# A change to a kernel

A Trainium2 kernel in Tile for eight cores. Each change is traced through the code before it is run; then its result is given, and at the end why.

## The inputs

From the reference program:

~~~python
kernel_name = 'mk_seq_preln_d1_jaxref_r4_b9e82a'
~~~

The reference program's inputs, by name, type and shape, before any split over the cores:

~~~text
L0_attn_qz: bfloat16 [4, 1024, 256]
L0_attn_ternary_factor_u: bfloat16 [1024, 256]
L0_attn_ternary_factor_v: bfloat16 [1024, 256]
L0_ffn_wq: bfloat16 [256, 256]
L0_ffn_wk: bfloat16 [256, 256]
L0_ffn_wv: bfloat16 [256, 256]
L0_ffn_wo: bfloat16 [256, 256]
L0_ffn_w1: bfloat16 [256, 1024]
L0_ffn_w2: bfloat16 [1024, 256]
L0_ffn_w3: bfloat16 [256, 1024]
L0_ffn_attn_norm_w: bfloat16 [256]
L0_ffn_ff_norm_w: bfloat16 [256]
L0_ffn_moe_norm_w: bfloat16 [256]
L0_ffn_router_w: bfloat16 [256, 8]
L0_ffn_ew1: bfloat16 [8, 256, 256]
L0_ffn_ew2: bfloat16 [8, 256, 256]
L0_ffn_ew3: bfloat16 [8, 256, 256]
~~~

## The kernel

This version passes the check below. Parts that the changes do not touch are left out, as marked.

~~~python
import ml_dtypes
import numpy as np
import concourse.bass as bass
from concourse import mybir
from concourse.replica_groups import get_cc_xor_peer_info
BF = mybir.dt.bfloat16
F32 = mybir.dt.float32
ACTF = mybir.ActivationFunctionType
OP = mybir.AluOpType
AX = mybir.AxisListType
EPS = 1e-5
NEG = -30000.0
SAFE = (75.0 / (0.25 * 256.0 * 1.03)) ** 2
def input_shard_spec():
    return {
        "L0_attn_qz": (("core_a", "core_b"), None, None),
        "L0_attn_ternary_factor_u": ("hbm", None),
        "L0_attn_ternary_factor_v": ("hbm", None),
    }
def _tables():
    kc = np.zeros((128, 1024), np.float32)
    qc = np.zeros((2, 128, 512), np.float32)
    for i in range(4):
        kc[32 * i + 16, :] = 1.0
        for j in range(4):
            kc[32 * i + 17 + j, 512 + 128 * j : 512 + 128 * (j + 1)] = 1.0
            qc[0, 32 * i + 17 + j, 128 * j : 128 * (j + 1)] = NEG
    mask = np.where(np.arange(128)[None, :] > np.arange(128)[:, None], NEG, 0.0)
    b16 = ml_dtypes.bfloat16
    return kc, qc.astype(b16), mask.astype(b16)
def kernel(tc, ins, outs):
    nc = tc.nc
    out = outs[0]
    x = ins["L0_attn_qz"]
    kc_np, qc_np, mask_np = _tables()
    kc_d = nc.inline_tensor(kc_np[:, 512:1024].astype(ml_dtypes.bfloat16), name="kconst")
    kb_d = nc.inline_tensor(np.ascontiguousarray(kc_np[:, 0:1]), name="kbias")
    qc_d = nc.inline_tensor(qc_np, name="qconst")
    mk_d = nc.inline_tensor(mask_np, name="cmask")
    bones_np = np.kron(np.eye(4), np.ones((32, 32))).astype(np.float32)
    bo_d = nc.inline_tensor(bones_np, name="blockones")
    id_d = nc.inline_tensor(np.eye(128, dtype=np.float32), name="identf32")
    from contextlib import ExitStack
    with ExitStack() as es:
        sb = es.enter_context(tc.sbuf_pool(name="sb", bufs=1))
# ... lines 46 to 48 left out
        def psF():
            return ps.tile([128, 1024], F32, name="F", tag="F", bufs=3)
        def psT():
            return ps.tile([128, 8, 128], BF, name="T", tag="F", bufs=3)
        def psT_f32():
            return ps.tile([128, 512], F32, name="Tf", tag="F", bufs=3)
        def psA():
            return ps.tile([128, 512], F32, name="A", tag="A", bufs=1)
        def psB():
            return ps.tile([128, 512], F32, name="B", tag="B", bufs=1)
        half = nc.sync.partition_id() % 2
        xl = sb.tile([128, 8, 256], BF, name="xl")
        xv = x[0].rearrange("(j two p) d -> two p j d", two=2, p=128)
        uf = sb.tile([128, 4, 256], BF, name="uf")
        vf = sb.tile([128, 4, 256], BF, name="vf")
# ... lines 64 to 68 left out
        recv = sb.tile([128, 8, 256], BF, name="recv")
        gath = sb.tile([128, 7, 4, 256], BF, name="gath")
        ident = sb.tile([128, 128], BF, name="ident")
        nc.vector.memset(ident[:], 0.0)
        nc.gpsimd.affine_select(out=ident[:], in_=ident[:], pattern=[[-1, 128]], compare_op=OP.not_equal,
                                fill=1.0, base=0, channel_multiplier=1)
        tri = sb.tile([128, 128], BF, name="tri")
# ... lines 76 to 78 left out
        mhalf = sb.tile([128, 4], F32, name="mhalf")
        nc.vector.memset(mhalf[:], -0.5)
        def rsqrt(o, i, scale, n):
            nc.gpsimd.tensor_scalar(o, i, scale, EPS, OP.mult, OP.add)
            nc.gpsimd.tensor_tensor(o, o, mhalf[:, 0:n], OP.pow)
        def ln_stats(src, mv):
            st = wk.tile([128, 6], F32, name="bn")
            nc.vector.bn_stats(out=st[:], in_=src)
            nc.vector.bn_aggr(out=mv, in_=st[:])
        def busy(n, out, lhsT, rhs):
            for _ in range(n):
                nc.tensor.matmul(out, lhsT=lhsT, rhs=rhs, start=True, stop=True)
        fTt = sb.tile([128, 2, 2, 512], BF, name="fTt", tag="r12")
        fT = {"u": fTt[:, 0, :, :], "v": fTt[:, 1, :, :]}
        z = sb.tile([128, 8, 256], BF, name="z", tag="r4")
        mv1 = sb.tile([128, 8, 2], F32, name="mv1")
        rs1 = sb.tile([128, 8], F32, name="rs1")
        nm1 = sb.tile([128, 8], F32, name="nm1")
        zT = sb.tile([128, 2, 1024], BF, name="zT", tag="r5")
        table = sb.tile([128, 1], F32, name="table")
        every = {mybir.EngineType.PE, mybir.EngineType.Activation, mybir.EngineType.DVE, mybir.EngineType.Pool}
        with tc.manual_schedule(engines=every):
# ... lines 101 to 117 left out
            for hh in range(2):
                sl = slice(4 * hh, 4 * hh + 4)
                nc.vector.scalar_tensor_tensor(out=nm1[:, sl], in0=mv1[:, sl, 0], scalar=-1.0, in1=rs1[:, sl],
                                               op0=OP.mult, op1=OP.mult)
                tp = psT()
                tps.append(tp)
                for i in range(4):
                    t = 4 * hh + i
                    if i % 2:
                        nc.scalar.activation(z[:, t, :], xl[:, t, :], ACTF.Identity, bias=nm1[:, t : t + 1],
                                             scale=rs1[:, t : t + 1])
                    else:
                        nc.vector.tensor_scalar(z[:, t, :], xl[:, t, :], mv1[:, t, 0:1], rs1[:, t : t + 1],
                                                OP.subtract, OP.mult)
                for i in range(4):
                    t = 4 * hh + i
# ... lines 134 to 138 left out
        def late(ins_):
            tc.add_manual_dep(ins_.ins, xd.ins.name,
                              mybir.DependencyInfo(mybir.DependencyClass.Sync, mybir.DependencyReason.DATA),
                              reason="weights after the tokens")
        def wload(name, k, n, t=None):
            if t is None:
                t = sb.tile([128, k, n], BF, name="w_" + name)
            late(nc.sync.dma_start(out=t[:, :, :], in_=ins["L0_ffn_" + name].rearrange("(k p) n -> p k n", p=128)))
            return t
        wqk = sb.tile([128, 2, 2, 256], BF, name="wqk", tag="r14")
        wq_r = wload("wq", 2, 256, wqk[:, 0, :, :])
# ... lines 150 to 152 left out
        kc = sb.tile([128, 512], BF, name="kc")
        late(nc.sync.dma_start(out=kc[:], in_=kc_d[:]))
        kb = sb.tile([128, 1], F32, name="kb")
        late(nc.sync.dma_start(out=kb[:], in_=kb_d[:]))
        qc = sb.tile([128, 512], BF, name="qc")
        late(nc.sync.dma_start(out=qc[:], in_=qc_d[bass.ds(half, 1)].rearrange("o p q -> (o p) q")))
        cmask = sb.tile([128, 128], BF, name="cmask")
        late(nc.sync.dma_start(out=cmask[:], in_=mk_d[:]))
        bones = sb.tile([128, 128], F32, name="bones")
        late(nc.sync.dma_start(out=bones[:], in_=bo_d[:]))
        identf = sb.tile([128, 128], F32, name="identf")
        late(nc.sync.dma_start(out=identf[:], in_=id_d[:]))
        wop = sb.tile([128, 4, 256], BF, name="wop")
        nc.gpsimd.memset(wop[:], 0.0)
        wo_v = ins["L0_ffn_wo"].rearrange("(g i d) n -> i d g n", g=4, i=4)
        for i in range(4):
            late(nc.sync.dma_start(out=wop[32 * i : 32 * i + 16, :, :], in_=wo_v[i]))
        nw = {}
        for nm in ("attn_norm_w", "ff_norm_w", "moe_norm_w"):
            t = sb.tile([128, 256], BF, name=nm)
            late(nc.sync.dma_start(out=t[:], in_=ins["L0_ffn_" + nm][:].partition_broadcast(128)))
            nw[nm] = t
        wqp = sb.tile([128, 2, 16, 32], BF, name="wqp")
        wkp = sb.tile([128, 2, 16, 32], BF, name="wkp")
        nc.gpsimd.memset(wqp[:], 0.0)
        nc.gpsimd.memset(wkp[:], 0.0)
        nc.gpsimd.tensor_copy(wqp[:, :, :, 0:16], wq_r.rearrange("p k (h d) -> p k h d", d=16))
        nc.gpsimd.tensor_copy(wkp[:, :, :, 0:16], wk_r.rearrange("p k (h d) -> p k h d", d=16))
        cnt = [0]
        def evict(o, i):
            cnt[0] += 1
            if cnt[0] % 2:
                nc.vector.tensor_copy(o, i)
            else:
                nc.scalar.copy(out=o, in_=i)
        UT = sb.tile([128, 4, 1024], BF, name="UT", tag="r1")
        VT = sb.tile([128, 4, 1024], BF, name="VT", tag="r2")
        Ut = sb.tile([128, 4, 8, 128], BF, name="Ut", tag="r3")
        Vt = sb.tile([128, 4, 8, 128], BF, name="Vt", tag="r9")
        def proj(dst, nm, hp, eng):
            F = psF()
            for n in range(2):
                for k in range(2):
                    nc.tensor.matmul(F[:, n * 512 : (n + 1) * 512], lhsT=fT[nm][:, k, hp * 128 : (hp + 1) * 128],
                                     rhs=zT[:, k, n * 512 : (n + 1) * 512], start=(k == 0), stop=(k == 1))
            if eng == "a":
                nc.scalar.copy(out=dst[:, hp, :], in_=F[:])
            else:
                nc.vector.tensor_copy(dst[:, hp, :], F[:])
        def projN(dst, nm, hp):
            F = psF()
            for t in range(8):
                for k in range(2):
                    nc.tensor.matmul(F[:, t * 128 : (t + 1) * 128], lhsT=zT[:, k, t * 128 : (t + 1) * 128],
                                     rhs=fT[nm][:, k, hp * 128 : (hp + 1) * 128], start=(k == 0), stop=(k == 1))
            nc.vector.tensor_copy(dst[:, hp, :, :].rearrange("p t r -> p (t r)"), F[:])
        def natT(dst, src, hp):
            nc.sync.dma_start_transpose(out=dst[:, hp, :, :], in_=src[:, hp, :])
        v1T = sb.tile([128, 4, 1024], BF, name="v1T", tag="r7")
        v2T = sb.tile([128, 4, 1024], BF, name="v2T", tag="r8")
        part1 = sb.tile([128, 1024], F32, name="part1", tag="r6")
# ... lines 214 to 219 left out
        live, sgT, acc, quad = {}, {}, {}, {}
        DIRECT = (6, 13, 20, 27, len(pairs) - 1)
        def do_F(p, j):
            hp, th, st, ti, pos = pairs[p]
            F = psF()
# ... lines 225 to 229 left out
            if j == 0:
                if p % 2 == 0:
                    quad[0] = sb.tile([128, 2, 2, 2, 512], BF, name="sg", tag="e%d" % (p // 2 % 3))
# ... lines 233 to 235 left out
            if j == 1 and p not in DIRECT:
                t = wk.tile([128, 2, 2, 4, 128], BF, name="sgT", tag="sgT", bufs=5)
# ... lines 238 to 240 left out
        def do_FT(p, j):
            hp, th, st, ti, pos = pairs[p]
            F = psF()
# ... lines 244 to 250 left out
            if j == 0:
                t = wk.tile([128, 2, 2, 512], BF, name="sgD", tag="sgT", bufs=5)
# ... lines 253 to 256 left out
        def do_v2(p):
            hp, th, st, ti, pos = pairs[p]
            if pos == 0:
                acc["v2"] = psA()
            A = acc["v2"]
            for j in range(2):
                for a in range(2):
                    nc.tensor.matmul(A[a * 64 : (a + 1) * 64, :], lhsT=Ut[:, hp, st + j, a * 64 : a * 64 + 64],
                                     rhs=live[p][:, j, a, :], start=(pos == 0 and j == 0), stop=(pos == 3 and j == 1))
            if pos == 3:
                nc.vector.tensor_copy(v2T[:, hp, th * 512 : (th + 1) * 512], A[:])
        def do_v1(p):
# ... lines 269 to 271 left out
            B = acc["v1"]
# ... lines 273 to 284 left out
        Gs = sb.tile([128, 8, 256], BF, name="Gs", tag="r10")
        xg = sb.tile([128, 8, 256], F32, name="xg", tag="r11")
        xr = xg
        x2 = sb.tile([128, 8, 256], F32, name="x2", tag="r1")
        def do_G(t0):
            G = ps.tile([128, 2, 256], F32, name="G", tag="F", bufs=3)
# ... lines 291 to 302 left out
        def send(src_q):
            for arm in tc.SwitchCoreId([mybir.EngineType.Pool]):
                pr = get_cc_xor_peer_info(arm.logical, 1, node_id_4=arm.node_id_4)
                cc.remote_dma(recv[:, 4 * (1 - src_q) : 4 * (1 - src_q) + 4, :], Gs[:, 4 * src_q : 4 * src_q + 4, :],
                              remote_sem=cc.sems[src_q], pid=pr.peer_pid, routing_id=pr.peer_routing_id,
                              dma_engine_mask=pr.peer_dma_mask)
        flag = sb.tile([128, 1], mybir.dt.int32, name="flag")
        gsum = sb.tile([128, 4], F32, name="gsum")
        gmx = sb.tile([128, 1], F32, name="gmx")
        def bound(st):
            if st < 2:
                for g in (2 * st, 2 * st + 1):
# ... lines 315 to 320 left out
                    gm = wk.tile([128, 128], F32, name="gm", tag="gm", bufs=2)
# ... lines 322 to 334 left out
        LAG = 4
        NP = len(pairs)
# ... lines 337 to 348 left out
        with tc.manual_schedule(engines={mybir.EngineType.PE, mybir.EngineType.SP}):
            proj(UT, "u", 0, "v")
            proj(VT, "v", 0, "a")
            for p in range(NP + LAG):
# ... lines 353 to 366 left out
                if p == NP - 1:
                    warm = sb.tile([128, 1], BF, name="warm")
# ... lines 369 to 377 left out
        ew = {}
        for n, nm in enumerate(("ew1", "ew3", "ew2")):
            t = sb.tile([128, 8, 2, 256], BF, name=nm, tag="e%d" % n)
# ... lines 381 to 394 left out
        z2 = sb.tile([128, 8, 256], BF, name="z2", tag="r4")
        z2f = sb.tile([128, 4, 256], F32, name="z2f", tag="r6")
        z2l = sb.tile([128, 4, 256], BF, name="z2l", tag="r13")
        mv2 = sb.tile([128, 8, 2], F32, name="mv2")
        rs2 = sb.tile([128, 8], F32, name="rs2")
        nm2 = sb.tile([128, 8], F32, name="nm2")
        xz = sb.tile([128, 4, 256], F32, name="xz", tag="r7")
        def ln2_stats(t0):
            sl = slice(t0, t0 + 2)
            for t in (t0, t0 + 1):
                ln_stats(x2[:, t, :], mv2[:, t, :])
            rsqrt(rs2[:, sl], mv2[:, sl, 1], 1.0, 2)
        def ln2_x(t0):
            sl = slice(t0, t0 + 2)
            nc.vector.tensor_tensor(x2[:, sl, :], xg[:, sl, :], recv[:, sl, :], OP.add)
        def ln2_z(t0, act):
            sl = slice(t0, t0 + 2)
            if act:
                nc.vector.scalar_tensor_tensor(out=nm2[:, sl], in0=mv2[:, sl, 0], scalar=-1.0, in1=rs2[:, sl],
                                               op0=OP.mult, op1=OP.mult)
            for t in (t0, t0 + 1):
                if act:
                    nc.scalar.activation(z2[:, t, :], x2[:, t, :], ACTF.Identity, bias=nm2[:, t : t + 1],
                                         scale=rs2[:, t : t + 1])
                else:
                    nc.vector.tensor_scalar(z2[:, t, :], x2[:, t, :], mv2[:, t, 0:1], rs2[:, t : t + 1],
                                            OP.subtract, OP.mult)
# ... lines 422 to 430 left out
        cc.wait_inc(cc.sems[0], 16, acquire=[recv[:, 4:8, :]])
        ps_ctx.__exit__(None, None, None)
        ps = es.enter_context(tc.psum_pool(name="ps2", bufs=1, reuse_waits="tile"))
        def psS():
            return ps.tile([128, 2, 512], F32, name="S", tag="S", bufs=2)
        hn = [0]
        def tagH():
            hn[0] += 1
            return "H%d" % (hn[0] % 2)
        def psH(tag=None):
            return ps.tile([128, 512], F32, name="H", tag=tag or tagH(), bufs=1)
        def psT():
            return ps.tile([128, 8, 128], BF, name="T", tag=tagH(), bufs=1)
        def psA():
            return ps.tile([128, 512], F32, name="A", tag="A", bufs=1)
        def psB():
            return ps.tile([128, 512], F32, name="B", tag="B", bufs=1)
        z2T = sb.tile([128, 2, 1024], BF, name="z2T", tag="r5")
        z2lT = sb.tile([128, 2, 512], BF, name="z2lT", tag="r14")
        KT = sb.tile([128, 4, 1024], BF, name="KT", tag="r2")
        QT = sb.tile([128, 4, 512], BF, name="QT", tag="r12")
        vp = sb.tile([128, 8, 16, 32], BF, name="vp", tag="r9")
        nc.gpsimd.memset(vp[:], 1.0)
        def ln2_T(t0, eng):
            tp = psT()
            for i in range(2):
                for k in range(2):
                    nc.tensor.transpose(tp[:, 2 * k + i, :], z2[:, t0 + i, k * 128 : (k + 1) * 128], ident[:])
            o, i_ = z2T[:, :, t0 * 128 : (t0 + 2) * 128], tp[:, 0:4, :].rearrange("p (k i) s -> p k (i s)", k=2)
            if eng:
                nc.scalar.copy(out=o, in_=i_)
            else:
                nc.vector.tensor_copy(o, i_)
        def ln2_f(t0):
            sl = slice(t0, t0 + 2)
            nc.vector.scalar_tensor_tensor(out=nm2[:, sl], in0=mv2[:, sl, 0], scalar=-1.0, in1=rs2[:, sl],
                                           op0=OP.mult, op1=OP.mult)
            for t in (t0, t0 + 1):
                nc.scalar.activation(z2f[:, t, :], x2[:, t, :], ACTF.Identity, bias=nm2[:, t : t + 1],
                                     scale=rs2[:, t : t + 1])
        def ln2_low():
            for t in range(4):
                nc.gpsimd.tensor_tensor(z2l[:, t, :], z2f[:, t, :], z2[:, t, :], OP.subtract)
            for t in range(4):
                nc.gpsimd.tensor_tensor(xz[:, t, :], x2[:, t, :], z2f[:, t, :], OP.add)
        def heads(wt, hh, g2, put):
            F = psS()
            for n in range(2):
                g = 2 * g2 + n
                for k in range(2):
                    nc.tensor.matmul(F[:, n, :], lhsT=wt[:, k, 4 * g : 4 * g + 4, :].rearrange("p h d -> p (h d)"),
                                     rhs=z2T[:, k, hh * 512 : (hh + 1) * 512], start=(k == 0), stop=(k == 1))
            put(slice(2 * g2, 2 * g2 + 2), F)
        def put_q(gs, F):
            nc.vector.tensor_tensor(QT[:, gs, :], F[:], qc[:].unsqueeze(1).to_broadcast([128, 2, 512]), OP.add)
        def put_k0(gs, F):
            nc.scalar.activation(KT[:, gs, 0:512], F[:], ACTF.Identity, bias=kb[:])
        def put_k1(gs, F):
            nc.vector.tensor_tensor(KT[:, gs, 512:1024], F[:], kc[:].unsqueeze(1).to_broadcast([128, 2, 512]), OP.add)
        def vproj(t0):
            F = psS()
            for i in range(4):
                for k in range(2):
                    nc.tensor.matmul(F[:, i // 2, (i % 2) * 256 : (i % 2) * 256 + 256],
                                     lhsT=z2T[:, k, (t0 + i) * 128 : (t0 + i + 1) * 128],
                                     rhs=wv[:, k, :], start=(k == 0), stop=(k == 1))
            nc.scalar.copy(out=vp[:, t0 : t0 + 4, :, 0:16], in_=F[:].rearrange("p b (i h d) -> p (b i) h d", i=2, d=16))
        def lowT():
            tp = psT()
            for k in range(2):
                for i in range(4):
                    nc.tensor.transpose(tp[:, 4 * k + i, :], z2l[:, i, k * 128 : (k + 1) * 128], ident[:])
            nc.vector.tensor_copy(z2lT[:], tp[:].rearrange("p (k i) s -> p k (i s)", k=2))
        gbc = sb.tile([128, 8, 512], BF, name="gbc", tag="r8")
        gateb = sb.tile([128, 4, 8], BF, name="gateb")
        def router():
            lg = psH()
            for i in range(4):
                n = 0
                for src in (z2T, z2lT):
                    for k in range(2):
                        nc.tensor.matmul(lg[:, i * 8 : (i + 1) * 8], lhsT=src[:, k, i * 128 : (i + 1) * 128], rhs=rw[:, k, :],
                                         start=(n == 0), stop=(n == 3))
                        n += 1
            lgv = lg[:, 0:32].rearrange("p (i e) -> p i e", e=8)
            lmax = sb.tile([128, 4], F32, name="lmax")
            nc.vector.tensor_reduce(lmax[:], lgv, AX.X, OP.max)
            ev = sb.tile([128, 4, 8], F32, name="ev")
            nc.vector.tensor_tensor(ev[:], lgv, lmax[:].unsqueeze(2).to_broadcast([128, 4, 8]), OP.subtract)
            nc.scalar.activation(ev[:], ev[:], ACTF.Exp)
            esum = sb.tile([128, 4], F32, name="esum")
            nc.vector.tensor_reduce(esum[:], ev[:], AX.X, OP.add)
            nc.vector.reciprocal(esum[:], esum[:])
            top = sb.tile([128, 4, 8], F32, name="top")
            rep = sb.tile([128, 4, 8], F32, name="rep")
            for i in range(4):
                nc.vector.max(out=top[:, i, :], in_=ev[:, i, :])
            nc.vector.memset(top[:, :, 2:8], -5.0)
            for i in range(4):
                nc.vector.match_replace(out=rep[:, i, :], in_to_replace=top[:, i, :], in_values=ev[:, i, :], imm_value=0.0)
            gate = sb.tile([128, 4, 8], F32, name="gate")
            nc.vector.tensor_tensor(gate[:], ev[:], rep[:], OP.subtract)
            nc.vector.tensor_tensor(gateb[:], gate[:], esum[:].unsqueeze(2).to_broadcast([128, 4, 8]), OP.mult)
        def gates():
            for q in range(4):
                gp = psS()
                for u in range(2):
                    e = 2 * q + u
                    for i in range(4):
                        nc.tensor.matmul(gp[:, u, i * 128 : (i + 1) * 128],
                                         lhsT=gateb[:, i, e : e + 1].to_broadcast([128, 128]),
                                         rhs=ident[:], start=True, stop=True)
                if q % 2:
                    nc.vector.tensor_scalar(gbc[:, 2 * q : 2 * q + 2, :], gp[:], 0.5, None, OP.mult)
                else:
                    nc.scalar.activation(gbc[:, 2 * q : 2 * q + 2, :], gp[:], ACTF.Copy, scale=0.5)
        def row_maxima():
            mx = wk.tile([128, 4, 2, 16], F32, name="mx", tag="mx", bufs=1)
            mpad = wk.tile([128, 16, 32], BF, name="mpad", tag="mpad", bufs=1)
            nc.vector.memset(mpad[:], 0.0)
            for j in range(4):
                n = (j + 1) * 128
                for h in range(16):
                    g, i = h // 4, h % 4
                    for w in range(2):
                        F = psH()
                        nc.tensor.matmul(F[:, 0:n], lhsT=QT[32 * i : 32 * i + 32, g, j * 128 : (j + 1) * 128],
                                         rhs=KT[32 * i : 32 * i + 32, g, w * 512 : w * 512 + n],
                                         start=True, stop=True, tile_position=(32 * i, 0))
                        if w == 0:
                            nc.tensor.matmul(F[:, j * 128 : n], lhsT=ident[:], rhs=cmask[:], start=False, stop=True,
                                             skip_group_check=True)
                        nc.vector.tensor_reduce(mx[:, j, w, h : h + 1], F[:, 0:n], AX.X, OP.max)
                nc.vector.tensor_tensor(mx[:, j, 0, :], mx[:, j, 0, :], mx[:, j, 1, :], OP.max)
                nc.vector.tensor_scalar(mpad[:, :, 16], mx[:, j, 0, :], -1.0, None, OP.mult)
                tp = psT()
                for g in range(4):
                    nc.tensor.transpose(tp[:, g, :], mpad[:, 4 * g : 4 * g + 4, :].rearrange("p h d -> p (h d)"), ident[:])
                nc.vector.tensor_tensor(QT[:, :, j * 128 : (j + 1) * 128], QT[:, :, j * 128 : (j + 1) * 128],
                                        tp[:, 0:4, :], OP.add)
        oT = sb.tile([128, 4, 512], BF, name="oT", tag="r10")
        pvs, Ps = {}, {}
        def att_S(st):
            F = [psS() for _ in range(2)]
            for w in range(2):
                for g, j, q0, n, off, _, _ in st:
                    kt = 4 * w + j
                    for i in range(4):
                        nc.tensor.matmul(F[i // 2][:, i % 2, w * 256 + off : w * 256 + off + n],
                                         lhsT=KT[32 * i : 32 * i + 32, g, kt * 128 : (kt + 1) * 128],
                                         rhs=QT[32 * i : 32 * i + 32, g, q0 : q0 + n],
                                         start=True, stop=True, tile_position=(32 * i, 0))
            P = wk.tile([128, 4, 2, 256], BF, name="P", tag="sgT", bufs=5)
            for i in range(2):
                nc.scalar.activation(P[:, 2 * i : 2 * i + 2, :, :].rearrange("p i w n -> p (i w n)"),
                                     F[i][:].rearrange("p i n -> p (i n)"), ACTF.Exp, scale=0.25)
            Ps[st] = P
        def att_mask(st):
            P = Ps[st]
            offs = [off for g, j, q0, n, off, _, _ in st if q0 == 128 * j]
            if len(offs) == 2:
                v = P[:, :, 0, :].rearrange("p i (o n) -> p i o n", o=2)
                nc.vector.tensor_tensor(v, v, tri[:].unsqueeze(1).unsqueeze(1).to_broadcast([128, 4, 2, 128]), OP.min)
            elif offs:
                v = P[:, :, 0, offs[0] : offs[0] + 128]
                nc.vector.tensor_tensor(v, v, tri[:].unsqueeze(1).to_broadcast([128, 4, 128]), OP.min)
        def att_PV(st):
            P = Ps.pop(st)
            for g, j, q0, n, off, acc, col in st:
                new = acc not in pvs
                if new:
                    pvs[acc] = psB() if acc == "0b" else psA()
                for w in (1, 0):
                    kt = 4 * w + j
                    for i in range(4):
                        nc.tensor.matmul(pvs[acc][32 * i : 32 * i + 32, col : col + n], lhsT=vp[:, kt, 4 * g + i, :],
                                         rhs=P[:, i, w, off : off + n], start=(new and w == 1), stop=True,
                                         tile_position=(0, 32 * i), skip_group_check=True)
        pTs = {}
        def norm_a(acc, width):
            pT = wk.tile([128, 16, 32], F32, name="pT", tag="pT", bufs=2)
            nc.vector.transpose(pT[:, 0 : width // 32, :].rearrange("p c r -> p (c r)"), pvs[acc][:, 0:width])
            pTs[acc] = pT
        def norm_b(acc, parts):
            n = parts[-1][2] + parts[-1][3]
            pT = pTs.pop(acc)[:, 0 : n // 32, :]
            rc = wk.tile([128, 16], F32, name="rc", tag="rc", bufs=2)
            nc.vector.reciprocal(rc[:, 0 : n // 32], pT[:, :, 16])
            oN = wk.tile([128, 16, 32], BF, name="oN", tag="oN", bufs=2)
            nc.vector.tensor_tensor(oN[:, 0 : n // 32, :], pT,
                                    rc[:, 0 : n // 32].unsqueeze(2).to_broadcast([128, n // 32, 32]), OP.mult)
            oNf = oN[:].rearrange("p c r -> p (c r)")
            for g, q0, c, w in parts:
                nc.vector.transpose(oT[:, g, q0 : q0 + w], oNf[:, c : c + w])
        def rms_scale(src, pre=1.0):
            junk = wk.tile([128, 256], BF, name="junk", tag="junk", bufs=2)
            ss = wk.tile([128, 1], F32, name="ss", tag="ss", bufs=4)
            nc.scalar.activation(junk[:], src, ACTF.Square, scale=pre, accum_out=ss[:])
            rs = wk.tile([128, 1], F32, name="rs", tag="rs", bufs=4)
            rsqrt(rs[:], ss[:], 1.0 / 256.0, 1)
            return rs
        def mm_glu(H, wt, rhs, nm):
            n = 512 // nm
            for m in range(nm):
                for k in range(2):
                    nc.tensor.matmul(H[:, m * n : (m + 1) * n], lhsT=wt(k, m), rhs=rhs(k), start=(k == 0), stop=(k == 1))
        def glu_a(H, wa, rhs, nm):
            mm_glu(H, wa, rhs, nm)
            n = 512 // nm
            th_ = wk.tile([128, nm, n], BF, name="th_", tag="th_", bufs=2)
            nc.scalar.activation(th_[:].rearrange("p m n -> p (m n)"), H, ACTF.Tanh, scale=0.5)
            am = wk.tile([128, nm, n], BF, name="am", tag="am", bufs=2)
            nc.vector.scalar_tensor_tensor(out=am[:], in0=th_[:], scalar=1.0,
                                           in1=H.rearrange("p (m n) -> p m n", m=nm), op0=OP.add, op1=OP.mult)
            return am
        def glu_b(H, wb, rhs, dst, nm, am):
            mm_glu(H, wb, rhs, nm)
            nc.vector.tensor_tensor(dst, am[:], H.rearrange("p (m n) -> p m n", m=nm), OP.mult)
        base = sb.tile([128, 4, 256], F32, name="base", tag="r11")
        hb = sb.tile([128, 4, 256], BF, name="hb", tag="r13")
        hT = sb.tile([128, 2, 512], BF, name="hT", tag="r14")
        fg = sb.tile([128, 8, 512], BF, name="fg", tag="r3")
        ob = sb.tile([128, 4, 256], BF, name="ob")
        ams, g2s, mos, mss = {}, {}, {}, {}
        def exp_a(hf, e):
            q0 = 256 * hf
            ams[hf, e] = glu_a(psH("H0")[:], lambda k, m: ew["ew1"][:, e, k, m * 128 : (m + 1) * 128],
                               lambda k: z2T[:, k, q0 : q0 + 256], 2)
        def exp_b(hf, e):
            q0 = 256 * hf
            gg = wk.tile([128, 2, 256], BF, name="gg", tag="gg", bufs=3)
            glu_b(psH("H1")[:], lambda k, m: ew["ew3"][:, e, k, m * 128 : (m + 1) * 128],
                  lambda k: z2T[:, k, q0 : q0 + 256], gg[:], 2, ams.pop((hf, e)))
            g2 = wk.tile([128, 2, 256], BF, name="g2", tag="g2", bufs=3)
            nc.gpsimd.tensor_tensor(g2[:], gg[:], gbc[:, e : e + 1, q0 : q0 + 256].to_broadcast([128, 2, 256]), OP.mult)
            g2s[hf, e] = g2
        def exp_O(hf, e):
            if e == 0:
                mos[0] = psB()
            mo, g2 = mos[0], g2s.pop((hf, e))
            for m in range(2):
                for i in range(2):
                    nc.tensor.matmul(mo[:, i * 256 : (i + 1) * 256], lhsT=g2[:, m, i * 128 : (i + 1) * 128],
                                     rhs=ew["ew2"][:, e, m, :], start=(e == 0 and m == 0 and i == 0),
                                     stop=(e == 7 and m == 1), skip_group_check=True)
        def moe_copy(hf):
            ms = wk.tile([128, 2, 256], F32, name="ms", tag="ms", bufs=1)
            nc.vector.tensor_copy(ms[:].rearrange("p i n -> p (i n)"), mos[0][:])
            mss[hf] = ms
        def moe_ss(hf):
            mss[hf, "rs"] = [rms_scale(mss[hf][:, i, :]) for i in range(2)]
        def moe_out(hf):
            for i in range(2):
                t = 2 * hf + i
                nc.vector.scalar_tensor_tensor(out=base[:, t, :], in0=mss[hf][:, i, :], scalar=mss[hf, "rs"][i][:],
                                               in1=nw["moe_norm_w"][:], op0=OP.mult, op1=OP.mult)
                nc.gpsimd.tensor_tensor(base[:, t, :], base[:, t, :], xz[:, t, :], OP.add)
        def dense_a(t):
            ao = psH()[:, 0:256]
            for g in range(4):
                nc.tensor.matmul(ao, lhsT=oT[:, g, t * 128 : (t + 1) * 128], rhs=wop[:, g, :],
                                 start=(g == 0), stop=(g == 3))
            rs = rms_scale(ao)
            tm = wk.tile([128, 256], F32, name="tm", tag="tm", bufs=2)
            nc.vector.tensor_tensor(tm[:], ao, nw["attn_norm_w"][:], OP.mult)
            nc.vector.scalar_tensor_tensor(out=hb[:, t, :], in0=tm[:], scalar=rs[:], in1=z2f[:, t, :],
                                           op0=OP.mult, op1=OP.add)
            nc.vector.scalar_tensor_tensor(out=base[:, t, :], in0=tm[:], scalar=rs[:], in1=base[:, t, :],
                                           op0=OP.mult, op1=OP.add)
        def dense_t(t):
            tp = psT()
            for k in range(2):
                nc.tensor.transpose(tp[:, k, :], hb[:, t, k * 128 : (k + 1) * 128], ident[:])
            nc.vector.tensor_copy(hT[:, :, t * 128 : (t + 1) * 128], tp[:, 0:2, :])
        def dense_h(t, u, wide=False):
            c0 = 4 * u * 128
            H = psS() if wide else None
            H = (H[:, 0, :], H[:, 1, :]) if wide else (psH("H0")[:], psH("H1")[:])
            am = glu_a(H[0], lambda k, m: w1[:, k, c0 + m * 128 : c0 + (m + 1) * 128],
                       lambda k: hT[:, k, t * 128 : (t + 1) * 128], 4)
            glu_b(H[1], lambda k, m: w3[:, k, c0 + m * 128 : c0 + (m + 1) * 128],
                  lambda k: hT[:, k, t * 128 : (t + 1) * 128], fg[:, 4 * u : 4 * u + 4, t * 128 : (t + 1) * 128], 4, am)
        def dense_o(t):
            fo = psH()[:, 0:256]
            for m in range(8):
                nc.tensor.matmul(fo, lhsT=fg[:, m, t * 128 : (t + 1) * 128], rhs=w2[:, m, :],
                                 start=(m == 0), stop=(m == 7))
            rs = rms_scale(fo, 0.5)
            tm = wk.tile([128, 256], F32, name="tm", tag="tm", bufs=2)
            nc.vector.tensor_tensor(tm[:], fo, ffh[:], OP.mult)
            nc.vector.scalar_tensor_tensor(out=ob[:, t, :], in0=tm[:], scalar=rs[:], in1=base[:, t, :],
                                           op0=OP.mult, op1=OP.add)
        ffh = sb.tile([128, 256], F32, name="ffh")
        nc.gpsimd.tensor_scalar(ffh[:], nw["ff_norm_w"][:], 0.5, None, OP.mult)
        ov = out.rearrange("b (j two p) d -> b two p j d", two=2, p=128)
        def gather(hf, a, b, q):
            sl = slice(2 * hf + a, 2 * hf + b)
            sem = cc.sems[2 + q]
            for arm in tc.SwitchCoreId([mybir.EngineType.Pool]):
                r = arm.logical % 8
                if r:
                    pr = get_cc_xor_peer_info(arm.logical, r, node_id_4=arm.node_id_4)
                    cc.remote_dma(gath[:, r - 1, sl, :], ob[:, sl, :], remote_sem=sem, pid=pr.peer_pid,
                                  routing_id=pr.peer_routing_id, dma_engine_mask=pr.peer_dma_mask)
                else:
                    n = sum(get_cc_xor_peer_info(arm.logical, q, node_id_4=arm.node_id_4).peer_dma_mask.bit_count()
                            for q in range(1, 8))
                    cc.wait_inc(sem, n, acquire=[gath[:, :, sl, :]])
        ex = [(hf, e) for hf in (1, 0) for e in range(8)]
        every = {mybir.EngineType.PE, mybir.EngineType.DVE, mybir.EngineType.Activation, mybir.EngineType.Pool}
        with tc.manual_schedule(engines=every):
            Fw = psS()
            busy(14, Fw[:, 0, :], ident[:], wv[:].rearrange("p k n -> p (k n)"))
            ln2_z(0, False)
            ln2_T(0, True)
            ln2_f(0)
            ln2_stats(2)
            ln2_x(4)
            ln2_z(2, False)
            ln2_T(2, True)
            ln2_f(2)
            ln2_stats(4)
            ln2_x(6)
            ln2_stats(6)
            ln2_low()
            ln2_z(4, True)
            heads(wqp, 0, 0, put_q)
            heads(wkp, 0, 0, put_k0)
            ln2_z(6, True)
            heads(wqp, 0, 1, put_q)
            heads(wkp, 0, 1, put_k0)
            lowT()
            ln2_T(4, False)
            ln2_T(6, False)
            vproj(0)
            router()
            heads(wkp, 1, 0, put_k1)
            heads(wkp, 1, 1, put_k1)
            vproj(4)
            gates()
        with tc.If(unsafe):
            row_maxima()
        steps, ends = [], {}
        for gp in range(2):
            for u in range(2):
                for j in range(3):
                    steps.append(((2 * gp + u, j, 256, 256, 0, "3%d" % gp, 256 * u),))
            steps.append(tuple((2 * gp + u, 3, 384, 128, 128 * u, "3%d" % gp, 256 * u + 128) for u in range(2)))
            ends[len(steps) - 1] = ("3%d" % gp, 512, [(2 * gp + u, 256, 256 * u, 256) for u in range(2)])
        for g in range(4):
            steps.append(tuple((g, j, 128, 128, 128 * j, "1", 128 * g) for j in range(2)))
        ends[len(steps) - 1] = ("1", 512, [(g, 128, 128 * g, 128) for g in range(4)])
        for gp in range(2):
            acc = "0" + "ab"[gp]
            steps.append(tuple((2 * gp + u, 0, 0, 128, 128 * u, acc, 128 * u) for u in range(2)))
            ends[len(steps) - 1] = (acc, 256, [(2 * gp + u, 0, 128 * u, 128) for u in range(2)])
        NS = len(steps)
        mid = {n: [] for n in range(NS + 1)}
        post = {n: [] for n in range(NS + 1)}
        for u in range(16):
            mid[u + 2].append(lambda u=u: exp_O(*ex[u]))
        for hf, u in ((1, 7), (0, 15)):
            post[u + 2].append(lambda hf=hf: moe_copy(hf))
            post[u + 3].append(lambda hf=hf: moe_ss(hf))
            post[u + 4].append(lambda hf=hf: moe_out(hf))
        mid[16] += [lambda: dense_a(2), lambda: dense_a(3)]
        mid[17] += [lambda: dense_t(2), lambda: dense_t(3), lambda: dense_h(2, 0)]
        mid[18] += [lambda: dense_h(2, 1), lambda: dense_h(3, 0)]
        mid[19] += [lambda: dense_h(3, 1), lambda: dense_o(2)]
        with tc.manual_schedule(engines=every):
            nb = None
            for n in range(NS + 1):
                if n < 16:
                    exp_a(*ex[n])
                if nb:
                    norm_b(nb[0], nb[2])
                    nb = None
                if n < NS:
                    att_S(steps[n])
                for f in mid[n]:
                    f()
                if n:
                    att_PV(steps[n - 1])
                if n < 16:
                    exp_b(*ex[n])
                if n - 1 in ends:
                    nb = ends[n - 1]
                    norm_a(nb[0], nb[1])
                if n < NS:
                    att_mask(steps[n])
                for f in post[n]:
                    f()
            norm_b(nb[0], nb[2])
            dense_a(1)
            dense_o(3)
            dense_a(0)
            dense_t(1)
            dense_h(1, 0)
        gather(1, 0, 2, 0)
        with tc.manual_schedule(engines=every):
            dense_h(1, 1, True)
            dense_t(0)
            dense_h(0, 0)
            dense_h(0, 1, True)
            dense_o(1)
        gather(0, 1, 2, 1)
        with tc.manual_schedule(engines=every):
            dense_o(0)
        gather(0, 0, 1, 2)
        is0 = nc.sync.partition_id() == 0
        with tc.If(is0):
            for sl in (slice(2, 4), slice(1, 2), slice(0, 1)):
                nc.sync.dma_start(out=ov[0, 0][:, sl, :], in_=ob[:, sl, :])
                for r in range(1, 8):
                    nc.sync.dma_start(out=ov[r // 2, r % 2][:, sl, :], in_=gath[:, r - 1, sl, :])
~~~

## The check

Each version is built for the chip and then run in the instruction-level simulator with its race detector on. The run must end, and the outputs must be finite and agree with the reference within bounds. A version can fail by a data race, a semaphore race, a deadlock, NaN or inf, wrong values, a read of memory that it has not written, or a refusal by the build. The simulator fills memory that was never written with NaN and refuses most reads of bytes that still belong to an earlier tile. Tile gives a tile its slot at its first write; tiles of one tag take their slots in the order in which the code first writes them, while other ready work may be reordered; a deadlock over slots is found when the kernel is built.

## Change 1, to the kernel above

~~~diff
--- before.py
+++ after.py
@@ -19,15 +19,15 @@
     }
 def _tables():
     kc = np.zeros((128, 1024), np.float32)
-    qc = np.zeros((2, 128, 512), np.float32)
+    qc = np.zeros((2, 128, 4), np.float32)
     for i in range(4):
         kc[32 * i + 16, :] = 1.0
         for j in range(4):
             kc[32 * i + 17 + j, 512 + 128 * j : 512 + 128 * (j + 1)] = 1.0
-            qc[0, 32 * i + 17 + j, 128 * j : 128 * (j + 1)] = NEG
+            qc[0, 32 * i + 17 + j, j] = NEG
     mask = np.where(np.arange(128)[None, :] > np.arange(128)[:, None], NEG, 0.0)
     b16 = ml_dtypes.bfloat16
-    return kc, qc.astype(b16), mask.astype(b16)
+    return kc, qc, mask.astype(b16)
 def kernel(tc, ins, outs):
     nc = tc.nc
     out = outs[0]
@@ -154,7 +154,7 @@
         late(nc.sync.dma_start(out=kc[:], in_=kc_d[:]))
         kb = sb.tile([128, 1], F32, name="kb")
         late(nc.sync.dma_start(out=kb[:], in_=kb_d[:]))
-        qc = sb.tile([128, 512], BF, name="qc")
+        qc = sb.tile([128, 4], F32, name="qc")
         late(nc.sync.dma_start(out=qc[:], in_=qc_d[bass.ds(half, 1)].rearrange("o p q -> (o p) q")))
         cmask = sb.tile([128, 128], BF, name="cmask")
         late(nc.sync.dma_start(out=cmask[:], in_=mk_d[:]))
@@ -468,9 +468,10 @@
             for t in (t0, t0 + 1):
                 nc.scalar.activation(z2f[:, t, :], x2[:, t, :], ACTF.Identity, bias=nm2[:, t : t + 1],
                                      scale=rs2[:, t : t + 1])
-        def ln2_low():
-            for t in range(4):
+        def ln2_low(t0):
+            for t in (t0, t0 + 1):
                 nc.gpsimd.tensor_tensor(z2l[:, t, :], z2f[:, t, :], z2[:, t, :], OP.subtract)
+        def ln2_xz():
             for t in range(4):
                 nc.gpsimd.tensor_tensor(xz[:, t, :], x2[:, t, :], z2f[:, t, :], OP.add)
         def heads(wt, hh, g2, put):
@@ -482,7 +483,9 @@
                                      rhs=z2T[:, k, hh * 512 : (hh + 1) * 512], start=(k == 0), stop=(k == 1))
             put(slice(2 * g2, 2 * g2 + 2), F)
         def put_q(gs, F):
-            nc.vector.tensor_tensor(QT[:, gs, :], F[:], qc[:].unsqueeze(1).to_broadcast([128, 2, 512]), OP.add)
+            for b in range(4):
+                nc.scalar.activation(QT[:, gs, b * 128 : (b + 1) * 128], F[:, :, b * 128 : (b + 1) * 128],
+                                     ACTF.Identity, bias=qc[:, b : b + 1])
         def put_k0(gs, F):
             nc.scalar.activation(KT[:, gs, 0:512], F[:], ACTF.Identity, bias=kb[:])
         def put_k1(gs, F):
@@ -599,7 +602,7 @@
             for g, j, q0, n, off, acc, col in st:
                 new = acc not in pvs
                 if new:
-                    pvs[acc] = psB() if acc == "0b" else psA()
+                    pvs[acc] = psA()
                 for w in (1, 0):
                     kt = 4 * w + j
                     for i in range(4):
@@ -646,24 +649,27 @@
         def glu_b(H, wb, rhs, dst, nm, am):
             mm_glu(H, wb, rhs, nm)
             nc.vector.tensor_tensor(dst, am[:], H.rearrange("p (m n) -> p m n", m=nm), OP.mult)
-        base = sb.tile([128, 4, 256], F32, name="base", tag="r11")
         hb = sb.tile([128, 4, 256], BF, name="hb", tag="r13")
         hT = sb.tile([128, 2, 512], BF, name="hT", tag="r14")
         fg = sb.tile([128, 8, 512], BF, name="fg", tag="r3")
         ob = sb.tile([128, 4, 256], BF, name="ob")
         ams, g2s, mos, mss = {}, {}, {}, {}
-        def exp_a(hf, e):
+        def exp_a(hf, e, H=None):
             q0 = 256 * hf
-            ams[hf, e] = glu_a(psH("H0")[:], lambda k, m: ew["ew1"][:, e, k, m * 128 : (m + 1) * 128],
+            ams[hf, e] = glu_a(psH("H0")[:] if H is None else H, lambda k, m: ew["ew1"][:, e, k, m * 128 : (m + 1) * 128],
                                lambda k: z2T[:, k, q0 : q0 + 256], 2)
-        def exp_b(hf, e):
+        def exp_b(hf, e, H=None):
             q0 = 256 * hf
             gg = wk.tile([128, 2, 256], BF, name="gg", tag="gg", bufs=3)
-            glu_b(psH("H1")[:], lambda k, m: ew["ew3"][:, e, k, m * 128 : (m + 1) * 128],
+            glu_b(psH("H1")[:] if H is None else H, lambda k, m: ew["ew3"][:, e, k, m * 128 : (m + 1) * 128],
                   lambda k: z2T[:, k, q0 : q0 + 256], gg[:], 2, ams.pop((hf, e)))
             g2 = wk.tile([128, 2, 256], BF, name="g2", tag="g2", bufs=3)
             nc.gpsimd.tensor_tensor(g2[:], gg[:], gbc[:, e : e + 1, q0 : q0 + 256].to_broadcast([128, 2, 256]), OP.mult)
             g2s[hf, e] = g2
+        def exp_wide(hf, e):
+            H = psS()
+            exp_a(hf, e, H[:, 0, :])
+            exp_b(hf, e, H[:, 1, :])
         def exp_O(hf, e):
             if e == 0:
                 mos[0] = psB()
@@ -679,12 +685,14 @@
             mss[hf] = ms
         def moe_ss(hf):
             mss[hf, "rs"] = [rms_scale(mss[hf][:, i, :]) for i in range(2)]
+        def moe_w(hf):
+            for i in range(2):
+                nc.gpsimd.tensor_tensor(mss[hf][:, i, :], mss[hf][:, i, :], nw["moe_norm_w"][:], OP.mult)
         def moe_out(hf):
             for i in range(2):
                 t = 2 * hf + i
-                nc.vector.scalar_tensor_tensor(out=base[:, t, :], in0=mss[hf][:, i, :], scalar=mss[hf, "rs"][i][:],
-                                               in1=nw["moe_norm_w"][:], op0=OP.mult, op1=OP.mult)
-                nc.gpsimd.tensor_tensor(base[:, t, :], base[:, t, :], xz[:, t, :], OP.add)
+                nc.vector.scalar_tensor_tensor(out=xz[:, t, :], in0=mss[hf][:, i, :], scalar=mss[hf, "rs"][i][:],
+                                               in1=xz[:, t, :], op0=OP.mult, op1=OP.add)
         def dense_a(t):
             ao = psH()[:, 0:256]
             for g in range(4):
@@ -695,7 +703,7 @@
             nc.vector.tensor_tensor(tm[:], ao, nw["attn_norm_w"][:], OP.mult)
             nc.vector.scalar_tensor_tensor(out=hb[:, t, :], in0=tm[:], scalar=rs[:], in1=z2f[:, t, :],
                                            op0=OP.mult, op1=OP.add)
-            nc.vector.scalar_tensor_tensor(out=base[:, t, :], in0=tm[:], scalar=rs[:], in1=base[:, t, :],
+            nc.vector.scalar_tensor_tensor(out=xz[:, t, :], in0=tm[:], scalar=rs[:], in1=xz[:, t, :],
                                            op0=OP.mult, op1=OP.add)
         def dense_t(t):
             tp = psT()
@@ -710,15 +718,17 @@
                        lambda k: hT[:, k, t * 128 : (t + 1) * 128], 4)
             glu_b(H[1], lambda k, m: w3[:, k, c0 + m * 128 : c0 + (m + 1) * 128],
                   lambda k: hT[:, k, t * 128 : (t + 1) * 128], fg[:, 4 * u : 4 * u + 4, t * 128 : (t + 1) * 128], 4, am)
-        def dense_o(t):
+        def dense_o(t, *before):
             fo = psH()[:, 0:256]
             for m in range(8):
                 nc.tensor.matmul(fo, lhsT=fg[:, m, t * 128 : (t + 1) * 128], rhs=w2[:, m, :],
                                  start=(m == 0), stop=(m == 7))
             rs = rms_scale(fo, 0.5)
+            for f in before:
+                f(0)
             tm = wk.tile([128, 256], F32, name="tm", tag="tm", bufs=2)
             nc.vector.tensor_tensor(tm[:], fo, ffh[:], OP.mult)
-            nc.vector.scalar_tensor_tensor(out=ob[:, t, :], in0=tm[:], scalar=rs[:], in1=base[:, t, :],
+            nc.vector.scalar_tensor_tensor(out=ob[:, t, :], in0=tm[:], scalar=rs[:], in1=xz[:, t, :],
                                            op0=OP.mult, op1=OP.add)
         ffh = sb.tile([128, 256], F32, name="ffh")
         nc.gpsimd.tensor_scalar(ffh[:], nw["ff_norm_w"][:], 0.5, None, OP.mult)
@@ -749,25 +759,27 @@
             ln2_z(2, False)
             ln2_T(2, True)
             ln2_f(2)
+            ln2_low(0)
             ln2_stats(4)
             ln2_x(6)
+            ln2_low(2)
             ln2_stats(6)
-            ln2_low()
             ln2_z(4, True)
             heads(wqp, 0, 0, put_q)
             heads(wkp, 0, 0, put_k0)
+            lowT()
             ln2_z(6, True)
             heads(wqp, 0, 1, put_q)
             heads(wkp, 0, 1, put_k0)
-            lowT()
+            router()
             ln2_T(4, False)
             ln2_T(6, False)
+            ln2_xz()
             vproj(0)
-            router()
+            vproj(4)
+            gates()
             heads(wkp, 1, 0, put_k1)
             heads(wkp, 1, 1, put_k1)
-            vproj(4)
-            gates()
         with tc.If(unsafe):
             row_maxima()
         steps, ends = [], {}
@@ -781,27 +793,29 @@
             steps.append(tuple((g, j, 128, 128, 128 * j, "1", 128 * g) for j in range(2)))
         ends[len(steps) - 1] = ("1", 512, [(g, 128, 128 * g, 128) for g in range(4)])
         for gp in range(2):
-            acc = "0" + "ab"[gp]
-            steps.append(tuple((2 * gp + u, 0, 0, 128, 128 * u, acc, 128 * u) for u in range(2)))
-            ends[len(steps) - 1] = (acc, 256, [(2 * gp + u, 0, 128 * u, 128) for u in range(2)])
+            steps.append(tuple((2 * gp + u, 0, 0, 128, 128 * u, "0", 256 * gp + 128 * u) for u in range(2)))
+        ends[len(steps) - 1] = ("0", 512, [(g, 0, 128 * g, 128) for g in range(4)])
         NS = len(steps)
         mid = {n: [] for n in range(NS + 1)}
         post = {n: [] for n in range(NS + 1)}
-        for u in range(16):
-            mid[u + 2].append(lambda u=u: exp_O(*ex[u]))
-        for hf, u in ((1, 7), (0, 15)):
-            post[u + 2].append(lambda hf=hf: moe_copy(hf))
-            post[u + 3].append(lambda hf=hf: moe_ss(hf))
-            post[u + 4].append(lambda hf=hf: moe_out(hf))
-        mid[16] += [lambda: dense_a(2), lambda: dense_a(3)]
-        mid[17] += [lambda: dense_t(2), lambda: dense_t(3), lambda: dense_h(2, 0)]
+        units = {}
+        for u, n in enumerate((0, 1, 2, 3, 4, 6, 7, 8, 9, 10, 12, 13)):
+            units[n] = u
+            mid[n + 2].append(lambda u=u: exp_O(*ex[u]))
+            if u == 7:
+                post[n + 2].append(lambda: moe_copy(1))
+                post[n + 3].append(lambda: (moe_ss(1), moe_w(1)))
+                post[n + 4].append(lambda: moe_out(1))
+        mid[15] += [lambda: dense_a(2)]
+        mid[16] += [lambda: dense_a(3), lambda: dense_t(2)]
+        mid[17] += [lambda: dense_h(2, 0), lambda: dense_t(3)]
         mid[18] += [lambda: dense_h(2, 1), lambda: dense_h(3, 0)]
         mid[19] += [lambda: dense_h(3, 1), lambda: dense_o(2)]
         with tc.manual_schedule(engines=every):
             nb = None
             for n in range(NS + 1):
-                if n < 16:
-                    exp_a(*ex[n])
+                if n in units:
+                    exp_a(*ex[units[n]])
                 if nb:
                     norm_b(nb[0], nb[2])
                     nb = None
@@ -811,8 +825,8 @@
                     f()
                 if n:
                     att_PV(steps[n - 1])
-                if n < 16:
-                    exp_b(*ex[n])
+                if n in units:
+                    exp_b(*ex[units[n]])
                 if n - 1 in ends:
                     nb = ends[n - 1]
                     norm_a(nb[0], nb[1])
@@ -820,19 +834,29 @@
                     att_mask(steps[n])
                 for f in post[n]:
                     f()
+            exp_wide(*ex[12])
             norm_b(nb[0], nb[2])
             dense_a(1)
+            exp_wide(*ex[13])
             dense_o(3)
             dense_a(0)
-            dense_t(1)
-            dense_h(1, 0)
         gather(1, 0, 2, 0)
         with tc.manual_schedule(engines=every):
-            dense_h(1, 1, True)
+            exp_O(*ex[12])
+            dense_t(1)
+            exp_wide(*ex[14])
+            dense_h(1, 0)
+            exp_O(*ex[13])
             dense_t(0)
+            exp_wide(*ex[15])
+            dense_h(1, 1)
+            exp_O(*ex[14])
             dense_h(0, 0)
             dense_h(0, 1, True)
-            dense_o(1)
+            exp_O(*ex[15])
+            moe_copy(0)
+            moe_ss(0)
+            dense_o(1, moe_w, moe_out)
         gather(0, 1, 2, 1)
         with tc.manual_schedule(engines=every):
             dense_o(0)
~~~

### Trace

1. Diff in order.
   - `_tables`/`qc`: table becomes [2,128,4] float32, tile `qc` [128,4] F32.
   - `ln2_low(t0)` does two `z2l` tiles (tag r13); `ln2_xz` splits off the `xz` writes (r7).
   - `put_q`: four ScalarE activations with per-partition bias, PSUM S to `QT`.
   - `att_PV`: every accumulator from `psA`.
   - `base` (r11) is removed; `moe_out`, `dense_a` and `dense_o` use `xz`.
   - `exp_a`/`exp_b` take an optional H; `exp_wide` uses one S tile.
   - `moe_w`: in-place GpSimd product on `ms`. `dense_o` gains `*before`.
   - First schedule block reordered; "0a"/"0b" merged into "0"; expert units spread over 12 trips, four moved to the end around the gathers.

2. `qc`. Are values and operands the same? Old `qc[0, 32i+17+j, 128j:128(j+1)] = NEG` was constant over each 128-column block. New bias `qc[:, b:b+1]` gives partition 32i+17+b NEG for block b and 0 for the others, and row 1 of the table stays zero. For gs=0:2 and b=3, F[:, :, 384:512] is [128,2,128] and the output QT[:, 0:2, 384:512] is the same shape. The table is no longer cast (`return kc, qc, ...`), so the DMA moves F32 to F32. The bias is F32 [128,1] in SBUF; ScalarE may read PSUM and the Trainium skill lists a per-partition pointer bias for an activation. All four b cover 512 columns, so `QT` is fully written. Closed.

3. First block. Does any moved call read early? `ln2_low(0)` reads z2f and z2 for t=0,1, written by `ln2_z(0)` and `ln2_f(0)` above it. `ln2_low(2)` follows `ln2_z(2)` and `ln2_f(2)`. `lowT` reads z2l 0..3 after both. `router` reads z2T columns 0..511 from `ln2_T(0)`/`ln2_T(2)` and z2lT from `lowT`; `vproj(4)` and `heads(wkp,1,..)` follow `ln2_T(4)` and `ln2_T(6)`; `gates` follows `router`. `ln2_xz` reads x2 and z2f 0..3, all written. Tag orders: r14 is wqk, z2lT, hT; r13 has z2l before hb; both orders of first write still match the code order. Nothing reads ahead.

4. PSUM "0". NS: per gp 6+1 steps, so 14; then 4, so 18; then 2, so 20. Step 18 first item: `new` is true, so w=1 matmuls for i=0..3 carry start, each in its own quadrant. The second item (u=1) finds "0" in `pvs`, no start. Step 19 (cols 256, 384) also has no start. Would those columns add stale data? The Trainium skill says a first_mm clears the bits of the whole bank on the quadrants written, and a matmul with clear bits overwrites. So w=1 overwrites and w=0 adds, in all 512 columns. Slot A: "1" is read by `norm_a` at n=18 after `att_PV(steps[17])`; "0" is first written at n=19. `norm_a("0",512)` at n=20 reads columns all written, and parts (g,0,128g,128) match 256gp+128u. That question ends clean.

5. Bank B. `psB` is now only `mos`. Units: u=0→n=0, u=4→4, u=5→6, u=7→8, u=8→9, u=11→13. `exp_O(ex[7])` runs at mid[10], `moe_copy(1)` at post[10], and `exp_O(ex[8])` with e=0 takes the new psB at mid[11], after the copy. u=11 is at mid[15]. Units 12..15 follow after the loop, with start only at e=0 and `moe_copy(0)` after `exp_O(*ex[15])`. Same tile kept open across the gathers, with no competitor for tag B. No cycle.

6. wk slots. g2 has bufs 3: in the loop `exp_O` of n-2 precedes `exp_b` of n, so two are live afterwards. End: 12 and 13 made, O12, 14, O13, 15, O14, O15; at most two live. am/th_: each `exp_wide` and `dense_h` consumes its own at once. rs has bufs 4: `moe_ss(0)` makes two and `dense_o(1)` a third, before `moe_out` reads the first two; no fourth or fifth intervenes. ms has bufs 1: the second is first written after `moe_out(1)` at post[12]. In S, `exp_wide` takes one two-bank slot; its first half is read by Tanh and `am`, its second by `glu_b`, before the next needs it. The m=1 start in a bank clears bits only after group m=0 has ended.

7. Removal of `base`. Could `xz` miss or double a term? t=2,3: `ln2_xz` writes, `moe_out(1)` adds at post[12], `dense_a(2)` adds at mid[15], `dense_a(3)` at mid[16], `dense_o(2)` reads at mid[19], `dense_o(3)` after the loop. t=0,1: `dense_a(1)` and `dense_a(0)` add first, then `dense_o(1, moe_w, moe_out)` calls `f(0)`, adding both tiles before its final read; `dense_o(0)` comes later. Addition order does not matter. `moe_w(1)` runs after `moe_ss(1)`, so the square sum sees the unweighted `ms`; for hf=0 `moe_ss(0)` also precedes. GpSimd in place on SBUF with F32 and BF inputs is as in `z2l`, legal without PSUM. Every term lands once; Tile orders the Scalar read, Pool write and Vector read of `ms`.

8. Dense order. norm_b of "31" runs at n=15 (norm_a at n=14, ends[13]) before mid[15], so `dense_a(2)` sees `oT` 256:512. `dense_t(2)` at 16, `dense_h(2,0)` at 17, `dense_t(3)` at 17 then `dense_h(3,0)` at 18, both u=1 by 19. norm_b "1" at n=19 and "0" after the loop precede `dense_a(1)` and `dense_a(0)`. In the second block `dense_t(1)` precedes `dense_h(1,0)`, `dense_h(1,1)` precedes `dense_o(1)`, and `dense_t(0)` precedes both of row 0.

9. Gathers. `gather(1,0,2,0)` needs ob 2:4: `dense_o(2)` and `dense_o(3)` precede. The next needs ob 1, then ob 0; each is ready. Core 0 stops its Pool in `wait_inc` with experts 14 and 15 and `moe_w` queued behind it. Can that hang? The arms send only from cores with r≠0 to core 0, and no printed line makes another core wait on core 0 after this point, so the increments come. Semaphores and counts are unchanged. g2 of units 12 and 13 was queued on Pool before the gather.

10. Weighing. The riskiest new access is the accumulation into `xz` on either side of `moe_out(0)`, closed by `for f in before: f(0)` ahead of the final read; next is the start-free second half of "0", closed by the bank-wide clear. No fault was found. The `unsafe` lines are left out, which leaves a little doubt. The forecast is a pass.

Verdict before the run: it passes the check (chance of passing: 86 in 100).

### Result

The version passed the check.

## Why change 1 passed

A near version deadlocked:

~~~text
concourse.bass_interp.DeadlockException: Deadlock detected!
Tile B_4230 (needed by I-4231, InstMatmult from kernel.py::609) is waiting for a slot of tag 'B' (without tag= or offset=, a tile's tag is its name) of pool 'ps2' (bufs=1); all of that tag's slots are held by B_3697.
If the tiles on a line above must be live at the same time, raise bufs= for their tag or give some of them another tag.
Core 0, ins I-4232, InstMatmult from kernel.py::609 deadlocked waiting for instruction I-4231, InstMatmult from kernel.py::609 to start in instruction I-4232
[cut]
~~~

From that version to this one:

~~~diff
--- before.py
+++ after.py
@@ -603,5 +603,5 @@
                 new = acc not in pvs
                 if new:
-                    pvs[acc] = psB() if acc == "0b" else psA()
+                    pvs[acc] = psA()
                 for w in (1, 0):
                     kt = 4 * w + j
@@ -794,7 +794,6 @@
         ends[len(steps) - 1] = ("1", 512, [(g, 128, 128 * g, 128) for g in range(4)])
         for gp in range(2):
-            acc = "0" + "ab"[gp]
-            steps.append(tuple((2 * gp + u, 0, 0, 128, 128 * u, acc, 128 * u) for u in range(2)))
-            ends[len(steps) - 1] = (acc, 256, [(2 * gp + u, 0, 128 * u, 128) for u in range(2)])
+            steps.append(tuple((2 * gp + u, 0, 0, 128, 128 * u, "0", 256 * gp + 128 * u) for u in range(2)))
+        ends[len(steps) - 1] = ("0", 512, [(g, 0, 128 * g, 128) for g in range(4)])
         NS = len(steps)
         mid = {n: [] for n in range(NS + 1)}
~~~

The place that could most easily have broken is PSUM tag `B`, with `bufs=1`. `exp_O` takes it through `mos[0] = psB()` when `e == 0`. Unit 8 (hf 0) does so at trip 11, and the change moves `moe_copy(0)`, the last reader, behind the loop and the first gather. The slot therefore stays held through trip 20.

The near version still had `psB() if acc == "0b"`, and that accumulator is first written by `att_PV(steps[19])` at trip 20. PE keeps the written order under `manual_schedule`. The "0b" matmul waits for a slot that only `moe_copy(0)` frees, and that copy needs `exp_O` of units 12 to 15, which PE reaches later. The message fits: B_4230 waits for tag `B`, held by B_3697. It names line 609, which by the hunk at line 603 is the matmul of `att_PV`; "0b" is the only tile of tag `B` written there, so B_4230 is "0b". The only other tiles of that tag are the two of `mos`, and hf 0 had to take the slot from hf 1 at trip 11, before PE could reach trip 20, so B_3697 is the hf 0 `mos` tile.

In the kernel before, `moe_copy(0)` stood at `post[17]`, ahead of trip 20.

Here `pvs[acc] = psA()` and the single accumulator "0" keep attention off `B`. Tag `A` is free, because `norm_a` reads "1" at trip 18 and "0" starts at trip 19. In the start-free columns 128 to 511 the first write overwrites, since a `first_mm` clears its whole bank's bits on its quadrants (skill page). The slot rule comes from the message and code.

On a chip. No chip run of this version is shown, and a pass in the simulator leaves that open.

The trace in hindsight. The forecast was right. Step 5 decided it: "`psB` is now only `mos`" and "no competitor for tag B" is what separates this version from the deadlocked one. Step 10 nevertheless ranked the `xz` sums as riskiest.

Step 5, "kept open across the gathers", is false: one gather, `gather(1, 0, 2, 0)`, lies between unit 8 and `moe_copy(0)`.

Step 9, "Core 0 stops its Pool in `wait_inc`", is false: by default the call executes nothing and holds no engine; later accesses to the acquired `gath` slices wait.

Step 7, "GpSimd in place on SBUF with F32 and BF inputs is as in `z2l`", is false for the in-place part: `ln2_low` writes `z2l`, which is neither of its inputs. A printed in-place example is `rsqrt`, and its inputs are all F32.

Step 3's "x2 and z2f 0..3, all written" rests partly on left-out lines, since no printed line calls `ln2_x(0)` or `ln2_x(2)`. The pass settles this for the simulator.

To carry over. When a change delays the last reader of a PSUM tile whose tag has `bufs=1`, list every other tile of that tag and check that none is first written, in the engine's program order, after that tile's own first write and before that reader's inputs are done.
